# A change to a kernel

A Trainium2 kernel in raw Bass. Each change is traced through the code before it is run; then its result is given, and at the end why.

## The inputs

From the reference program:

~~~python
kernel_name = 'mk_early_fusion_d1_tok_img4096_r4_9c5c8c'
~~~

The reference program's inputs, by name, type and shape:

~~~text
x: float32 [16, 128, 64, 2]
txt: float32 [16, 77, 1024]
L0_tok_log_dt: float32 [128]
L0_tok_B: float32 [128, 64, 2]
L0_tok_inv_A_real: float32 [128, 64]
L0_tok_A_imag: float32 [128, 64]
L0_attn_Wqkv: float32 [1024, 1088]
L0_attn_Wo: float32 [1024, 1024]
L0_ffn_base_W: float32 [1024, 1024]
L0_ffn_base_b: float32 [1024]
L0_ffn_router_W: float32 [15, 1024]
L0_ffn_router_b: float32 [15]
L0_ffn_A: float32 [8, 16, 1024]
L0_ffn_B: float32 [8, 1024, 16]
L0_ffn_expert_map: int32 [15]
~~~

## The kernel

This version passes the check below. Parts that the changes do not touch are left out, as marked.

~~~python
import math
from contextlib import ExitStack
import numpy as np
import concourse.bass as bass
from concourse import mybir
F32, F32R, I32 = mybir.dt.float32, mybir.dt.float32r, mybir.dt.int32
ALU, ACT, AX = mybir.AluOpType, mybir.ActivationFunctionType, mybir.AxisListType
SEQS, CH, STATES = 16, 128, 64
TXT, DM = 77, 1024
S = CH + TXT
TOK = SEQS * S
HEADS, HD = 32, 32
KC = DM // 128
# ... lines 14 to 16 left out
AH = DM // 128
ROUND = 1.5 * 2.0 ** 23
TWO_PI = 6.28318
HCH = 16
MIX_STEPS = CH // HCH
QRING = 3
PAIRS = SEQS // 2
PT = 2 * S
# ... lines 25 to 28 left out
TILES = [(0, 0, CH), (0, CH, TXT), (1, 0, CH), (1, CH, TXT)]
# ... lines 30 to 41 left out
def wait_apart(eng, sem, count, met, met_count=1):
# ... lines 43 to 49 left out
    def __init__(self, eng, sem, base=0, met=None):
        self.eng, self.sem, self.base, self.n, self.met = eng, sem, base, 0, met
# ... lines 52 to 54 left out
    def wait(self, apart=False):
# ... lines 56 to 67 left out
def rsqrt_step(nc, k, y, v, t):
    if k == 0:
        return nc.vector.tensor_scalar(y.bitcast(I32), v.bitcast(I32), -0.5, RSQRT_GUESS, ALU.mult, ALU.add)
# ... lines 71 to 74 left out
    return nc.vector.scalar_tensor_tensor(out=y, in0=t, scalar=1.5, in1=y, op0=ALU.add, op1=ALU.mult)
# ... lines 76 to 78 left out
def exp_exact(nc, link, y, x, n, r):
    v = nc.vector
    link(v.tensor_scalar(n, x, 1.0 / math.log(2.0), ROUND, ALU.mult, ALU.add))
    link(v.tensor_scalar(n, n, ROUND, None, ALU.subtract))
    link(v.scalar_tensor_tensor(out=r, in0=n, scalar=-0.693359375, in1=x, op0=ALU.mult, op1=ALU.add))
    link(v.scalar_tensor_tensor(out=r, in0=n, scalar=0.693359375 - math.log(2.0), in1=r, op0=ALU.mult, op1=ALU.add))
    link(v.tensor_scalar(y, r, 1.0 / 5040, None, ALU.mult))
    for k in (6, 5, 4, 3, 2, 1):
        link(v.scalar_tensor_tensor(out=y, in0=y, scalar=1.0 / math.factorial(k), in1=r, op0=ALU.add, op1=ALU.mult))
    link(v.tensor_scalar(n.bitcast(I32), n, 2.0 ** 23, 127 * 2.0 ** 23, ALU.mult, ALU.add))
    link(v.scalar_tensor_tensor(out=y, in0=y, scalar=1.0, in1=n, op0=ALU.add, op1=ALU.mult))
def mixer_block(nc, ctx, io, W):
    def sb(name, shape, dt=F32):
        return ctx.enter_context(nc.sbuf_tensor(name, shape, dt))
    def sem(name):
# ... lines 94 to 108 stand in the diff
        else:
            home = W["ht"][:, 2 * half + step % 2, :]
        return home.rearrange("p (h b) -> p h b", h=HCH // 2)
    BANKS_STEP = HCH // 4
    HALF = HCH // 2
    ps = [ctx.enter_context(nc.psum_tensor(f"mix_ps{i}", [128, 4, 128], F32)) for i in range(BANKS_STEP)]
    arg = [ctx.enter_context(nc.psum_tensor(f"mix_arg{i}", [128, HALF, 128], F32)) for i in range(2)]
    par_loaded, steps_loaded, x_loaded = sem("par_loaded"), sem("steps_loaded"), sem("x_loaded")
    ident_loaded, txt_copied = sem("ident_loaded"), sem("txt_copied")
    w_loaded, wqkv_copied = [sem(f"w_loaded{i}") for i in range(3)], sem("wqkv_copied")
# ... lines 119 to 124 stand in the diff
    frac_ready, wave_ready = sem("frac_ready"), sem("wave_ready")
    q_ready, x2_ready, x_ready = sem("q_ready"), sem("x2_ready"), sem("x_ready")
    mix_done, y_copied = sem("mix_done"), sem("y_copied")
    y_stored, w2_copied = [sem("y_stored0"), sem("y_stored1")], sem("w2_copied")
    LDT_IAR, BRE, BIM, AIM = par[:, 0:2], par[:, 2], par[:, 3], par[:, 4]
    DT, ARE, RE, TURNS, DRE, DIM_ = (small[:, i] for i in range(6))
    early = X2[:, 1].rearrange("p h a c -> p (h a c)")[:, 0:10 * CH].rearrange("p (i h) -> p i h", h=CH)
    TH, F_D, SIN1, SIN2, T0, T1, T2, T3, INV, T4 = (early[:, i] for i in range(10))
    DT_ARE, PAIR0, PAIR1 = small[:, 0:2], early[:, 4:6], early[:, 6:8]
    G1, G2 = tab[:, 0], tab[:, 3]
    ROWS = 64
    splits = [X[:, 1].rearrange("p h a c -> p (h a c)")[:, i * MIX_STEPS * ROWS:(i + 1) * MIX_STEPS * ROWS]
              .rearrange("p (s r) -> p s r", r=ROWS) for i in range(2)]
    PIECES = KC + 1
    h_rows = io["h_dram"].rearrange("(c s) (a b) -> a c s b", s=S, b=128)
# ... lines 140 to 146 stand in the diff
    scratch = tab[:, 1].rearrange("p h a -> p (h a)")
    st = scratch[:, 0:24].rearrange("p (c a b) -> p c a b", c=2, a=2)
    mvt = scratch[:, 24:28].rearrange("p (c a) -> p c a", c=2)
    rs, rt, ve = (scratch[:, 28 + 2 * i:30 + 2 * i] for i in range(3))
    txt_done = sem("txt_done")
    with nc.Block() as block:
        @block.sync
# ... lines 154 to 161 stand in the diff
            for dst, name in ((xre, "x_re"), (xim, "x_im")):
                for half in halves:
                    sp.dma_start(dst[half], io[name]).then_inc(x_loaded, 16)
            sp.dma_start(io["wqkv_dram"], io["Wqkv"]).then_inc(wqkv_copied, 16)
            sp.dma_start(io["h_dram"].rearrange("(c s) d -> c s d", s=S)[:, CH:S, :], io["txt"]).then_inc(txt_copied, 16)
            for step in range(MIX_STEPS):
                if step == 0:
                    sp.wait_ge(wqkv_copied, 16)
                    for n in range(PIECES // 3):
                        cols = slice(3 * n * DM, (3 * n + 3) * DM)
                        sp.dma_start(W["wq_lo"][:, cols].bitcast(F32), io["wqkv_dram"][:, cols]).then_inc(w_loaded[n], 16)
                if step == 1:
                    for dst, name in (("base_dram", "base_WT"), ("arw_dram", "ARW")):
                        sp.dma_start(io[dst], io[name]).then_inc(w2_copied, 16)
                if step == FINE - 1:
                    sp.wait_ge(q_ready, 2 * FINE)
                    for c in range(2):
                        sp.dma_start(W["ht"][0:TXT, 2 * c + 1, :], io["txt"][c]).then_inc(W["h_loaded"][2 * c + 1], 16)
                sp.wait_ge(y_copied, BANKS_STEP * (step + 1))
                for a in range(AH if step < LAST else SP_LAST):
                    sp.dma_start(h_rows[a][:, step * HCH:(step + 1) * HCH, :], Y[a * SEQS:(a + 1) * SEQS, step % 2]).then_inc(y_stored[step % 2], 16)
            for q in y_stored:
                sp.wait_ge(q, STORED_STEP * MIX_STEPS // 2)
            for c in range(2):
                sp.dma_start(W["ht"][0:CH, 2 * c, :], io["h_dram"][c * S:c * S + CH, :]).then_inc(W["h_loaded"][2 * c], 16)
            sp.wait_ge(txt_copied, 16)
            sp.wait_ge(w2_copied, 32)
        @block.scalar
        def _(act):
            def half_of(x, half):
                return x[:, HALF * half:HALF * half + HALF, :]
            def round_turns(step, half):
# ... lines 194 to 200 stand in the diff
                nc.scalar.activation(q, q, ACT.Sin, scale=-TWO_PI).then_inc(wave_ready, 1)
            def magnitudes(step):
                for half in range(2):
                    act.wait_ge(re_done, 2 * step + half + 1)
                    if step == LAST:
                        act.wait_ge(x_ready, MIX_STEPS // 2)
                        act.wait_ge(x2_ready, MIX_STEPS // 2)
# ... lines 208 to 233 stand in the diff
            def hi_piece(k):
                act.wait_ge(w_loaded[k // 3], 16)
                nc.scalar.activation(piece(W["wq_hi"], k), piece(W["wq_lo"], k).bitcast(F32), ACT.Copy).then_inc(w_hi, 1)
            def copy_out(step, q):
                if q == 0 and step == 1:
                    act.wait_ge(tab_ready, 2)
                elif q == 0 and step >= 2:
                    act.wait_ge(y_stored[step % 2], STORED_STEP * (step // 2))
                act.wait_ge(mix_done, step * BANKS_STEP + q + 1)
                nc.scalar.activation(Y[:, step % 2, 4 * q:4 * q + 4, :], ps[q][:], ACT.Copy).then_inc(y_copied, 1)
# ... lines 244 to 251 left out
            for step in range(MIX_STEPS):
                more = step + 2 < MIX_STEPS
# ... lines 254 to 266 left out
            act.wait_ge(y_copied, BANKS_STEP * MIX_STEPS)
            for a in range(SP_LAST, AH):
                act.dma_start(h_rows[a][:, LAST * HCH:CH, :], Y[a * SEQS:(a + 1) * SEQS, LAST % 2]).then_inc(y_stored[LAST % 2], 16)
        @block.vector
        def _(dve):
            one = Chain(dve, chain)
            link, free = one.done, one.issued
            v = nc.vector
            free(v.memset(X[:, 1].rearrange("p h a c -> p (h a c)")[:, 0:2 * MIX_STEPS * ROWS], 0.0))
            dve.wait_ge(par_loaded, 16)
            exp_exact(nc, link, DT_ARE, LDT_IAR, PAIR0, PAIR1)
            link(v.tensor_scalar(ARE, ARE, -1.0, None, ALU.mult))
            v.tensor_tensor(RE, ARE, DT, ALU.mult).then_inc(re_ready, 1)
# ... lines 280 to 300 stand in the diff
            def fraction(step):
                for half in range(2):
                    hs = slice(HALF * half, HALF * half + HALF)
                    dve.wait_ge(rounded, 2 * step + half + 1)
                    q = Q[:, step % QRING, hs]
                    v.scalar_tensor_tensor(out=q, in0=q, scalar=ROUND, in1=arg[half][:], op0=ALU.subtract, op1=ALU.subtract).then_inc(frac_ready, 1)
            def inputs(step):
                hs = slice(step * HCH, (step + 1) * HCH)
                if step == 0:
                    one.wait()
                    dve.wait_ge(x_loaded, 16 * X_LOADS)
                if step == 1:
                    dve.wait_ge(split_turned, 2)
                if step >= 2:
                    dve.wait_ge(mix_done, (step - 1) * BANKS_STEP)
                dve.wait_ge(tab_ready, 1 if step < MIX_STEPS // 2 else 2)
                v.tensor_tensor(X[:, step % 2], xre[:, hs].unsqueeze(2).to_broadcast((128, HCH, AH, SEQS)),
                                G1[:, hs].unsqueeze(3).to_broadcast((128, HCH, AH, SEQS)), ALU.mult).then_inc(x_ready, 1)
                v.tensor_tensor(X2[:, step % 2], xim[:, hs].unsqueeze(2).to_broadcast((128, HCH, AH, SEQS)),
                                G2[:, hs].unsqueeze(3).to_broadcast((128, HCH, AH, SEQS)), ALU.mult).then_inc(x2_ready, 1)
            def waves(step):
                dve.wait_ge(wave_ready, step + 1)
                for half in range(2):
# ... lines 324 to 330 stand in the diff
            link(v.reciprocal(INV, T2))
            link(v.tensor_scalar(INV, INV, 2.0, None, ALU.mult))
# ... lines 333 to 341 stand in the diff
            link(v.tensor_tensor(T1, T1, SIN2, ALU.mult))
            free(v.tensor_tensor(T2, T0, ARE, ALU.mult))
            free(v.tensor_tensor(T3, T1, AIM, ALU.mult))
            free(v.tensor_tensor(TH, T1, ARE, ALU.mult))
            link(v.tensor_tensor(T4, T0, AIM, ALU.mult))
            free(v.tensor_tensor(T2, T2, T3, ALU.add))
            link(v.tensor_tensor(TH, TH, T4, ALU.subtract))
            free(v.tensor_tensor(T2, T2, INV, ALU.mult))
            link(v.tensor_tensor(T3, TH, INV, ALU.mult))
            free(v.tensor_tensor(T0, BRE, T2, ALU.mult))
            free(v.tensor_tensor(T1, BIM, T3, ALU.mult))
            free(v.tensor_tensor(TH, BRE, T3, ALU.mult))
            link(v.tensor_tensor(T4, BIM, T2, ALU.mult))
            free(v.tensor_tensor(DRE, T0, T1, ALU.subtract))
            link(v.tensor_tensor(DIM_, TH, T4, ALU.add))
            def tables(part, link, free):
                hs = slice(part * CH // 2, (part + 1) * CH // 2)
                t1, t2, t3 = tab[:, 1, hs], tab[:, 2, hs], tab[:, 3, hs]
                ta, tc, td, te = (Y[:, 1].rearrange("p h b -> p (h b)")[:, i * 512:(i + 1) * 512].rearrange("p (h a) -> p h a", a=AH) for i in range(4))
                dre, dim = (z[:, hs].unsqueeze(2).to_broadcast((128, CH // 2, AH)) for z in (DRE, DIM_))
                free(v.tensor_tensor(t1, t1, t3, ALU.mult))
                link(v.tensor_tensor(t2, t2, t3, ALU.mult))
                free(v.tensor_tensor(ta, dre, t1, ALU.mult))
                free(v.tensor_tensor(tc, dim, t2, ALU.mult))
                free(v.tensor_tensor(td, dre, t2, ALU.mult))
# ... lines 367 to 373 stand in the diff
            waves(0)
            tables(1, link, free)
            one.wait()
            for step in range(LAST):
                inputs(step + 1)
                if step + 2 < MIX_STEPS:
                    fraction(step + 2)
                waves(step + 1)
            for c in range(2):
                dve.wait_ge(W["h_loaded"][2 * c + 1], 16)
                x = W["ht"][0:TXT, 2 * c + 1, :]
                free(v.bn_stats(st[0:TXT, c, 0, :], x[:, 0:512]))
                link(v.bn_stats(st[0:TXT, c, 1, :], x[:, 512:1024]))
                link(v.bn_aggr(mvt[0:TXT, c, :], st[0:TXT, c].rearrange("p a b -> p (a b)")))
            link(v.tensor_scalar(ve[0:TXT], mvt[0:TXT, :, 1], EPS, None, ALU.add))
            for k in range(RSQRT_LINKS):
                link(rsqrt_step(nc, k, rs[0:TXT], ve[0:TXT], rt[0:TXT]))
            for c in range(2):
                x = W["ht"][0:TXT, 2 * c + 1, :]
                v.tensor_scalar(x, x, mvt[0:TXT, c, 0:1], rs[0:TXT, c:c + 1], ALU.subtract, ALU.mult).then_inc(txt_done, 1)
# ... lines 394 to 397 left out
        def _(pe):
            def powers(step, half, kind, done):
                rows = slice(step % 2 * ROWS, step % 2 * ROWS + ROWS)
                for i in range(2):
                    last = nc.tensor.matmul(arg[half][:, 4 * i:4 * i + 4, :], args_w[rows, kind, step // 2, :],
                                            steps_r[half][rows, i * 512:(i + 1) * 512], start=True, stop=True)
# ... lines 404 to 411 left out
            def mix(step, q):
                pe.wait_ge(q_ready, 2 * step + q // 2 + 1)
                if step >= 1:
                    pe.wait_ge(y_copied, BANKS_STEP * (step - 1) + q + 1)
                for j in range(4 * q, 4 * q + 4):
                    for x, first in ((X, True), (X2, False)):
                        last = nc.tensor.matmul(ps[q][:, j % 4, :], x[:, step % 2, j].rearrange("p a c -> p (a c)"),
                                                Q[:, step % QRING, j, :], start=first, stop=not first)
                last.then_inc(mix_done, 1)
            pe.wait_ge(ident_loaded, 16)
            for i in range(2):
                pe.wait_ge(split_ready, i + 1)
# ... lines 424 to 439 stand in the diff
                mix(step, 0)
                if step + 2 < MIX_STEPS:
                    for half in range(2):
                        turns(step + 2, half)
                for q in (1, 2):
                    mix(step, q)
                if step + 2 < MIX_STEPS:
                    for half in range(2):
                        decay(step + 2, half)
                mix(step, 3)
def attention_block(nc, ctx, io, W):
    def sb(name, shape, dt=F32):
        return ctx.enter_context(nc.sbuf_tensor(name, shape, dt))
    def pb(name, shape):
        return ctx.enter_context(nc.psum_tensor(name, shape, F32))
    def sem(name):
        return ctx.enter_context(nc.semaphore(name))
    ident = W["ident"]
    wq = [W["wq_hi"][:, 0:KC * DM].rearrange("p (k m) -> p k m", k=KC), W["wq_lo"][:, 0:KC * DM].rearrange("p (k m) -> p k m", k=KC)]
    wkv = [w[:, KC * DM:(KC + 1) * DM].rearrange("p (k m) -> p k m", k=KC) for w in (W["wq_hi"], W["wq_lo"])]
    ht = W["ht"]
    stats, mv = sb("stats", [128, 4, 2, 6]), sb("mv", [128, 4, 2])
    rstd, rtmp, veps = sb("rstd", [128, 4]), sb("rtmp", [128, 4]), sb("veps", [128, 4])
    xT = [sb("xT_hi", [128, KC, PT], F32R), sb("xT_lo", [128, KC, PT], F32R)]
    q_hi, q_lo = sb("q_hi", [128, 2, PT], F32R), sb("q_lo", [128, 2, PT], F32R)
    QR = 3 * HD + 4
    Qs = sb("Qs", [128, 2, GH, PT], F32R)
    Ks = sb("Ks", [128, 2, 2, S + 1], F32R)
    crow = sb("crow", [128, 16 + 4 * (S + 1)])
    vT = sb("vT", [128, PT])
    V0, V1 = sb("V0", [128, 2, HD]), sb("V1", [128, 2, HD])
    mask = sb("mask", [128, 2 * 128])
    P = sb("P", [128, 2, GH, CH + S])
    nmax, den, rden = (sb(n, [128, 2, 2, 2, 4]) for n in ("nmax", "den", "rden"))
    PTR = sb("PTR", [128, 2, GH, S + TXT])
    PT0, PT1 = PTR[:, :, :, 0:S], PTR[:, :, :, S:S + TXT]
    att = sb("att", [128, 2, 2, S])
# ... lines 477 to 509 left out
        at = (slot - LN_SLOT) % SLOTS * GH + i - after
        return LN_AT.index(at) if at in LN_AT else None
# ... lines 512 to 517 left out
    def last_in(banks, bank):
        return max(i for i in range(KC) if banks[i] == bank)
# ... lines 520 to 529 left out
    def wo_piece(last, slot, i, after=0):
        turn = GH * slot + i - after + (GH * SLOTS if last is None else 0)
        return SPLIT_AT.index(turn) if last in (True, None) and turn in SPLIT_AT else None
# ... lines 533 to 536 left out
    def out_half(slot, i, after=0):
        at = GH * slot + i - OUT_FROM - after
        return (at // KC, at % KC) if 0 <= at < HALVES * KC else (None, None)
    def part_of(w, n):
        if MAIN[n] == "kv":
            return w[:, KC * DM:(KC + 1) * DM].rearrange("p (k m) -> p k m", k=KC)
        j = MAIN[n][1]
        return w[:, 0:KC * DM].rearrange("p (k m) -> p k m", k=KC)[:, :, 128 * j:128 * j + 128]
    def wo_stage(n):
        return ht[:, n % WO_RING, :].rearrange("p (k m) -> p k m", k=KC)
    def half_of(x, half):
        return x[:, half * KC // 2:(half + 1) * KC // 2, :]
# ... lines 549 to 565 left out
    with nc.Block() as block:
        @block.sync
        def _(sp):
            def load_h(p, s):
                c, t0, n = TILES[s]
                r0 = p * PT + (c * S + t0)
                sp.dma_start(ht[0:n, s, :], io["h_dram"][bass.ds(r0, n), :]).then_inc(h_loaded[s], 16)
# ... lines 573 to 579 left out
            def store_att(p, j):
                g, b = j // 2, j % 2
                sp.wait_ge(att_copied, 8 * p + j + 1)
                dst = io["att_dram"].rearrange("(k p) t -> p k t", p=128)[:, 2 * g:2 * g + 2, bass.ds(p * PT + b * S, S)]
                sp.dma_start(dst, att[:, b, :, :]).then_inc(att_stored[b], 16)
# ... lines 585 to 595 left out
            def load_res(t):
                sp.dma_start(ht[:, RES_SLOT[t], :], io["h_dram"][t * 128:(t + 1) * 128, :]).then_inc(res_loaded[t], 16)
            def store_res(t):
                sp.wait_ge(half_read, 2 * t + 2)
                sp.dma_start(io["h_dram"][t * 128:(t + 1) * 128, :], ht[:, RES_SLOT[t], :]).then_inc(res_stored, 16)
# ... lines 601 to 641 left out
            sp.dma_start(crow[96:100, :], io["rows"]).then_inc(const_loaded, 16)
# ... lines 643 to 650 left out
        def _(pe):
            def scores(p, j, i):
# ... lines 653 to 662 left out
                bank, q = sc[i % 2], Qs[0:QR, g % 2, i, b * S:(b + 1) * S]
                nc.tensor.matmul(bank[:, 0:CH], q[:, 0:CH], Ks[0:QR, g // 2, b, 0:CH], start=True, stop=True)
                nc.tensor.matmul(bank[0:TXT, CH:CH + S + 1], q[:, CH:S], Ks[0:QR, g // 2, b, :],
                                 start=True, stop=True).then_inc(scores_done, 1)
            def turn(p, j, i):
# ... lines 668 to 670 left out
                bank, src = pt[i % 2], P[:, j % 2, i, :]
                nc.tensor.transpose(bank[:, 0:CH], src[:, 0:CH], ident[:])
                nc.tensor.transpose(bank[:, CH:S], src[0:TXT, CH:2 * CH], ident[0:TXT, 0:TXT])
                nc.tensor.transpose(bank[0:TXT, S:S + TXT], src[0:TXT, 2 * CH:CH + S],
                                    ident[0:TXT, 0:TXT]).then_inc(transposed, 1)
            def values(p, j):
# ... lines 677 to 681 left out
                for q in range(4):
                    rows = slice(32 * q, 32 * q + 32)
                    nc.tensor.matmul(o[rows, 0:2 * S], V0[:, b, :], PT0[:, j % 2, q:q + 5:4, :], start=True, stop=False)
                for q in range(4):
                    rows = slice(32 * q, 32 * q + 32)
                    last = nc.tensor.matmul(o[rows, 0:2 * S].rearrange("p (c t) -> p c t", c=2)[:, :, CH:S],
                                            V1[0:TXT, b, :], PT1[0:TXT, j % 2, q:q + 5:4, :], start=False, stop=True)
                last.then_inc(av_done, 1)
            def three(out, w, cols, i):
                for m, (a, x) in enumerate(((0, 0), (0, 1), (1, 0))):
# ... lines 692 to 773 left out
        def _(act):
            def exp_head(p, j, i):
                act.wait_ge(scores_biased, 64 * p + 8 * j + i + 1)
                for t, (rows, cols) in enumerate(((slice(0, CH), slice(0, CH)), (slice(0, TXT), slice(CH, CH + S)))):
                    at = (rows, j % 2, i // 4, t, slice(i % 4, i % 4 + 1))
                    last = nc.scalar.activation(P[rows, j % 2, i, cols], P[rows, j % 2, i, cols], ACT.Exp, scale=-1.0,
                                                bias=nmax[at], accum_out=den[at])
                last.then_inc(exp_done, 1)
            def a_hi(t):
# ... lines 783 to 785 left out
                nc.scalar.activation(aT[t % 2][0], W["at"][:, t % 2], ACT.Copy).then_inc(ta_hi, 1)
            def hi_ln(p, i):
                act.wait_ge(ln_turned, KC * p + i + 1)
                nc.scalar.activation(xT[0][:, i, :], pr[banks_of(p)[i]][:, 0:PT], ACT.Copy).then_inc(ln_hi, 1)
            def hi_part(p, slot):
                what, src = MAIN[slot], pr[MAIN_BANK[slot]]
                act.wait_ge(main_done, SLOTS * p + slot + 1)
                if what == "kv":
# ... lines 794 to 798 left out
                    nc.scalar.activation(vT[96:128, :], src[96:128, 0:PT], ACT.Copy).then_inc(main_hi, 1)
                else:
                    k = what[1]
                    wait_count(act, q_stacked[k % 2], 16 * STACKS * (4 * p + k // 2))
                    nc.scalar.activation(q_hi[:, k % 2, :], src[:, 0:PT], ACT.Copy, scale=-SCALE).then_inc(main_hi, 1)
            def body(p, first, last):
                for slot, main, sj, tj, aj in slots(p, first, last):
                    for i in range(GH):
# ... lines 807 to 816 left out
                        if k is not None:
                            act.wait_ge(wo_loaded[k // 2], 16)
                            nc.scalar.activation(half_of(part_of(W["wq_hi"], k // 2), k % 2), half_of(wo_stage(k // 2), k % 2),
                                                 ACT.Copy).then_inc(wo_hi, 1)
                        if last is None and GH * slot + i in A_HI_AT:
                            a_hi(A_HI_AT.index(GH * slot + i))
                        if i == 6 and aj is not None:
# ... lines 824 to 826 left out
                            nc.scalar.activation(att[:, j % 2].rearrange("p c t -> p (c t)"), av[:, 0:2 * S], ACT.Copy).then_inc(att_copied, 1)
# ... lines 828 to 834 left out
        def _(pool):
            def apply_ln(p, s):
# ... lines 837 to 840 left out
                nc.gpsimd.tensor_scalar(ht[0:n, s, :], ht[0:n, s, :], mv[0:n, s, 0:1], rstd[0:n, s:s + 1],
                                        ALU.subtract, ALU.mult).then_inc(xn_ready, 1)
# ... lines 843 to 861 left out
            nc.gpsimd.tensor_copy(Qs[96:100].rearrange("p s h t -> p (s h) t"),
                                  crow[96:100, 0:16].unsqueeze(2).to_broadcast((4, 16, PT))).then_inc(rows_ready, 1)
# ... lines 864 to 868 left out
        def _(dve):
# ... lines 870 to 884 left out
            def a_lo(t, half):
                dve.wait_ge(ta_hi, t + 1)
                v.tensor_tensor(half_of(aT[t % 2][1], half), half_of(W["at"][:, t % 2], half), half_of(aT[t % 2][0], half).bitcast(F32),
                                ALU.subtract).then_inc(ta_lo, 1)
            def add_half(half):
# ... lines 890 to 892 left out
                v.tensor_tensor(ht[:, RES_SLOT[t], cols], pr[half % BANKS][:, 0:512], ht[:, RES_SLOT[t], cols], ALU.add).then_inc(half_read, 1)
            def lo_ln(p, i):
                dve.wait_ge(ln_hi, KC * p + i + 1)
                v.tensor_tensor(xT[1][:, i, :], pr[banks_of(p)[i]][:, 0:PT], xT[0][:, i, :].bitcast(F32), ALU.subtract).then_inc(ln_read, 1)
            def lo_part(p, slot):
                what, src = MAIN[slot], pr[MAIN_BANK[slot]]
                dve.wait_ge(main_hi, SLOTS * p + slot + 1)
                if what == "kv":
                    rows = src[HD:2 * HD, 0:PT].rearrange("p (b t) -> p b t", b=2)
# ... lines 902 to 905 left out
                else:
                    k = what[1]
                    v.scalar_tensor_tensor(out=q_lo[:, k % 2, :], in0=src[:, 0:PT], scalar=-SCALE,
                                           in1=q_hi[:, k % 2, :].bitcast(F32), op0=ALU.mult, op1=ALU.subtract).then_inc(main_read, 1)
# ... lines 910 to 931 left out
            def ln_apply(p, s, link, tiles=1):
# ... lines 933 to 935 left out
                v.tensor_scalar(ht[0:n, s, :], ht[0:n, s, :], mv[0:n, s, 0:1], rstd[0:n, s:s + 1],
                                ALU.subtract, ALU.mult).then_inc(xn_ready, tiles)
            def body(p, first, last):
                link = Chain(dve, chain, CHAINS * (p + 1) - TEXT_CHAINS if last is False else 0, const_ready)
                for slot, main, sj, tj, aj in slots(p, first, last):
                    for i in range(GH):
# ... lines 942 to 953 left out
                        if k is not None:
                            dve.wait_ge(wo_hi, k + 1)
                            hi, lo = (half_of(part_of(W[w], k // 2), k % 2) for w in ("wq_hi", "wq_lo"))
                            v.tensor_tensor(lo, half_of(wo_stage(k // 2), k % 2), hi.bitcast(F32), ALU.subtract).then_inc(wo_lo, 1)
# ... lines 958 to 993 left out
def mlp_block(nc, ctx, io, W):
    def sb(name, shape, dt=F32):
        return ctx.enter_context(nc.sbuf_tensor(name, shape, dt))
    def pb(name):
        return ctx.enter_context(nc.psum_tensor(name, [128, 512], F32))
    def sem(name):
        return ctx.enter_context(nc.semaphore(name))
# ... lines 1001 to 1009 left out
        half = (k - KC) * KC // 2
# ... lines 1011 to 1019 left out
    base_b, rout_b = W["ht"][:, 3, :], sb("rout_b", [128, ROUTES])
    emap, emapf, sel_map = sb("emap", [128, ROUTES], I32), sb("emapf", [128, ROUTES]), sb("sel_map", [128, EXPERTS, ROUTES])
    at, a_loaded = W["at"], W["a_loaded"]
# ... lines 1023 to 1057 left out
    def rows(u, par):
# ... lines 1059 to 1063 left out
    with nc.Block() as block:
        @block.sync
        def _(sp):
# ... lines 1067 to 1069 left out
            def load_res(t, par, n):
                sp.dma_start(rows(t, par)[0:n, :], io["h_dram"][bass.ds(row0(t), n), :]).then_inc(r_loaded[par], 16)
# ... lines 1072 to 1080 left out
            def body(t, par, half_t, n, n1, n2):
# ... lines 1082 to 1090 left out
                sp.dma_start(io["out"][bass.ds(row0(t), n), :], rows(t, par)[0:n, :]).then_inc(out_stored[par], 16)
# ... lines 1092 to 1098 left out
        def _(pe):
            def three(bank, n, lhs, w, cols, K, start=True, stop=True, between=None, between_at=KC // 2, reopen=False):
                for k in range(K):
                    if k == between_at and between is not None:
                        between()
                    for m, (a, b) in enumerate(((0, 0), (0, 1), (1, 0))):
                        last = nc.tensor.matmul(bank[0:n, 0:cols.stop - cols.start], lhs[a][:, k, 0:n], w[b][:, k, cols],
# ... lines 1106 to 1111 left out
            def attn_out(t, par, n, between=None):
# ... lines 1113 to 1119 left out
                three(wo_ps[0], n, a, wo, slice(0, 512), KC, between=(lambda: pe.wait_ge(a_lo, 1)) if first else None)
                if between is not None:
                    between()
                three(wo_ps[1], n, a, wo, slice(512, 1024), KC).then_inc(wo_done, 1)
# ... lines 1124 to 1130 left out
            def body(t, par, half_t, n, n1, n2):
# ... lines 1132 to 1136 left out
                three(base_ps[0], n, xT, w2, slice(*CHUNKS[0]), KC, between=lambda: pe.wait_ge(xT_lo, 2 * t + 2)).then_inc(ar_done, 1)
# ... lines 1138 to 1146 left out
                three(base_ps[1], n, xT, w2, slice(*CHUNKS[1]), KC, stop=False)
                three(base_ps[2], n, xT, w2, slice(*CHUNKS[2]), KC, stop=False, between_at=TURN_AT, between=turns)
# ... lines 1149 to 1151 left out
                zz = [q[:, 0:n].unsqueeze(1) for q in zT]
                for i, (bank, (at_col, cols)) in enumerate(zip(base_ps, OUT_AT)):
                    three(bank[:, at_col:at_col + cols.stop - cols.start], n, zz, wB, cols, 1, start=False, reopen=(i == 0)).then_inc(base_done, 1)
# ... lines 1155 to 1160 left out
        def _(act):
            def x_hi(t, n):
                for half in range(2):
                    act.wait_ge(xT_done, 2 * t + half + 1)
                    src = x_ps[half][:, :].rearrange("p (q t) -> p q t", q=4)[:, :, 0:n]
                    nc.scalar.activation(xT[0][:, 4 * half:4 * half + 4, 0:n], src, ACT.Copy).then_inc(xT_hi, 1)
            def a_first(half, done):
                k = slice(half * KC // 2, (half + 1) * KC // 2)
                nc.scalar.activation(aT[0][:, 0, k, :], at[:, 0, k, :], ACT.Copy).then_inc(done, 1)
            def a_split(half_t, t, par, n):
                act.wait_ge(a_loaded[par], 16 * half_t + 16)
                wait_count(act, wo_done, t - 1)
                nc.scalar.activation(aT[0][:, par, :, 0:n], at[:, par, :, 0:n], ACT.Copy).then_inc(a_hi, 1)
            def body(t, par, half_t, n, n1, n2):
                act.wait_ge(logits_ready, t + 1)
                nc.scalar.activation(ex[0:n], lg[0:n], ACT.Exp, bias=nm[0:n, 0:1], accum_out=dn[0:n, 0:1]).then_inc(exp_ready, 1)
                act.wait_ge(zT_done, t + 1)
                nc.scalar.activation(zT[0][:, 0:n], z_ps[:, 0:n], ACT.Copy).then_inc(zT_hi, 1)
# ... lines 1179 to 1186 left out
            for k in range(PIECES):
                act.wait_ge(w_loaded[k], 16)
                nc.scalar.activation(w2_part(w_hi, k), raw(k), ACT.Copy).then_inc(hi_split, 1)
# ... lines 1190 to 1192 left out
        def _(pool):
            def add_bias(t, par, n):
                pool.wait_ge(x_ready, t + 1)
                nc.gpsimd.tensor_tensor(rows(t, par)[0:n, :], rows(t, par)[0:n, :], base_b[0:n, :], ALU.add).then_inc(biased, 1)
# ... lines 1197 to 1204 left out
        def _(dve):
            v = nc.vector
            def residual_ln(t, par, half_t, n, link):
                dve.wait_ge(r_loaded[par], 16 * half_t + 16)
                if attends(t):
                    dve.wait_ge(wo_done, t + 1)
                    link.done(v.tensor_tensor(h2[0:n, par, 0:512], wo_ps[0][0:n, :], h2[0:n, par, 0:512], ALU.add))
                    v.tensor_tensor(h2[0:n, par, 512:1024], wo_ps[1][0:n, :], h2[0:n, par, 512:1024], ALU.add).then_inc(wo_read, 1)
                    dve.wait_ge(wo_read, t + 1)
                x = rows(t, par)
# ... lines 1215 to 1217 left out
                link.done(v.tensor_scalar(veps[0:n], mv[0:n, 1:2], EPS, None, ALU.add))
                rsqrt_newton(nc, link.done, rstd[0:n], veps[0:n], rtmp[0:n])
                wait_count(dve, xT_done, 2 * t)
                v.tensor_scalar(xn[0:n, :], x[0:n, :], mv[0:n, 0:1], rstd[0:n, 0:1], ALU.subtract, ALU.mult).then_inc(x_ready, 1)
            def lo_first(half, ready, done):
                k = slice(half * KC // 2, (half + 1) * KC // 2)
                dve.wait_ge(ready, 1)
                v.tensor_tensor(aT[1][:, 0, k, :], at[:, 0, k, :], aT[0][:, 0, k, :].bitcast(F32), ALU.subtract).then_inc(done, 1)
            def att_lo(t, par, n):
                dve.wait_ge(a_hi, t + 1)
                v.tensor_tensor(aT[1][:, par, :, 0:n], at[:, par, :, 0:n], aT[0][:, par, :, 0:n].bitcast(F32), ALU.subtract).then_inc(a_lo, 1)
            def x_lo(t, n, half):
                dve.wait_ge(xT_hi, 2 * t + half + 1)
                src = x_ps[half][:, :].rearrange("p (q t) -> p q t", q=4)[:, :, 0:n]
                c = slice(4 * half, 4 * half + 4)
                v.tensor_tensor(xT[1][:, c, 0:n], src, xT[0][:, c, 0:n].bitcast(F32), ALU.subtract).then_inc(xT_lo, 1)
            def add_base(t, par, n, i):
                at_col, cols = OUT_AT[i]
                dve.wait_ge(base_done, 3 * t + i + 1)
                x = rows(t, par)[0:n, cols]
                return v.tensor_tensor(x, base_ps[i][0:n, at_col:at_col + cols.stop - cols.start], x, ALU.add)
            def router(t, n, link):
                dve.wait_ge(ar_done, t + 1)
                link.done(v.tensor_tensor(lg[0:n], ar_ps[0:n, ER:ER + ROUTES], rout_b[0:n], ALU.add), apart=True)
# ... lines 1242 to 1246 left out
                link.done(v.tensor_tensor(er[0:n], ex[0:n], er[0:n], ALU.subtract))
                link.done(v.tensor_tensor(wsel[0:n], er[0:n].unsqueeze(1).to_broadcast((n, EXPERTS, ROUTES)), sel_map[0:n], ALU.mult))
                link.done(v.tensor_reduce(w8[0:n], wsel[0:n], AX.X, ALU.add))
# ... lines 1250 to 1252 left out
                v.scalar_tensor_tensor(out=z[0:n].rearrange("p (e r) -> p e r", e=EXPERTS),
                                       in0=ar_ps[0:n, 0:ER].rearrange("p (e r) -> p e r", e=EXPERTS), scalar=rd[0:n, 0:1],
                                       in1=w8[0:n].unsqueeze(2).to_broadcast((n, EXPERTS, RANK)), op0=ALU.mult, op1=ALU.mult).then_inc(z_ready, 1)
            def body(t, par, half_t, n, n1, n2):
# ... lines 1257 to 1263 left out
                v.tensor_tensor(zT[1][:, 0:n], z_ps[:, 0:n], zT[0][:, 0:n].bitcast(F32), ALU.subtract).then_inc(zT_lo, 1)
# ... lines 1265 to 1280 left out
            for k in range(PIECES):
                dve.wait_ge(hi_split, k + 1)
                v.tensor_tensor(w2_part(w_lo, k), raw(k), w2_part(w_hi, k).bitcast(F32), ALU.subtract).then_inc(lo_split, 1)
# ... lines 1284 to 1293 left out
def build(nc, io):
    with ExitStack() as whole:
        W = {"ident": whole.enter_context(nc.sbuf_tensor("ident", [128, 128], F32))}
        W["ht"] = whole.enter_context(nc.sbuf_tensor("ht", [128, 4, DM], F32))
        W["h_loaded"] = [whole.enter_context(nc.semaphore(f"h_loaded{i}")) for i in range(4)]
        for n in ("wq_hi", "wq_lo"):
            W[n] = whole.enter_context(nc.sbuf_tensor(n, [128, (KC + 1) * DM], F32R))
        with ExitStack() as ctx:
            mixer_block(nc, ctx, io, W)
        W["at"] = whole.enter_context(nc.sbuf_tensor("at", [128, 2, KC, 128], F32))
        W["a_loaded"] = [whole.enter_context(nc.semaphore(f"a_loaded{i}")) for i in range(2)]
# ... lines 1305 to 1308 left out
def constants():
    f = np.float32
    base = 2.0 ** (-2.0 ** (-(math.log2(HEADS) - 3)))
    slopes = (base ** np.arange(1, HEADS + 1, dtype=np.float64)).astype(f)
    hi = (((slopes.view(np.uint32) + np.uint32(0x800)) & np.uint32(0xFFFFF000))).view(f)
    lo = slopes - hi
    rows = np.zeros((4, 16 + 4 * (S + 1)), f)
    for slot in range(2):
        for late in range(2):
            g = slot + 2 * late
            rows[2 * late, slot * GH:(slot + 1) * GH] = hi[g * GH:(g + 1) * GH]
            rows[2 * late + 1, slot * GH:(slot + 1) * GH] = lo[g * GH:(g + 1) * GH]
    pos = np.zeros((2, 2, S + 1), f)
    pos[:, :, :S] = -np.arange(S, dtype=f)
    zero = np.zeros_like(pos[0])
    for late in range(2):
# ... lines 1325 to 1342 stand in the diff
        "rows": rows,
    }
def kernel(**inputs):
    import concourse.bacc as bacc
    from concourse.bass_utils import run_bass_kernel_spmd
    g = {k: np.asarray(v) for k, v in inputs.items()}
    x, wqkv = g["x"], g["L0_attn_Wqkv"]
    arw = np.zeros((DM, 144), np.float32)
    arw[:, 0:ER] = g["L0_ffn_A"].reshape(ER, DM).T
    arw[:, ER:ER + ROUTES] = g["L0_ffn_router_W"].T
    laid = {
# ... lines 1354 to 1356 left out
        "par": np.concatenate([np.stack([np.broadcast_to(g["L0_tok_log_dt"], (64, CH)), g["L0_tok_inv_A_real"].T,
                                         g["L0_tok_B"][..., 0].T, g["L0_tok_B"][..., 1].T, g["L0_tok_A_imag"].T], 1)] * 2, 0),
        "Wqkv": np.concatenate([wqkv[:, 0:DM].reshape(KC, 128, KC, 4, HD).transpose(1, 0, 2, 4, 3).reshape(128, KC * DM),
                                wqkv[:, [*[DM + i % HD for i in range(3 * HD)], *range(DM + HD, DM + 2 * HD)]]
                                .reshape(KC, 128, 128).transpose(1, 0, 2).reshape(128, DM)], 1),
        "Wo": g["L0_attn_Wo"].reshape(KC, 128, KC, 128).transpose(2, 1, 0, 3),
# ... lines 1363 to 1365 left out
        "ARW": arw.reshape(KC, 128, 144).transpose(1, 0, 2),
        "BT": g["L0_ffn_B"].transpose(0, 2, 1).reshape(ER, DM),
# ... lines 1368 to 1371 left out
    arrays, io = {}, {}
    for name, a in laid.items():
        a = np.ascontiguousarray(a)
        arrays[f"in_{name}"] = a
        io[name] = nc.dram_tensor(f"in_{name}", a.shape, mybir.dt.from_np(a.dtype), kind="ExternalInput").ap()
    io["h_dram"] = nc.dram_tensor("h_dram", (TOK, DM), F32, kind="Internal").ap()
    io["att_dram"] = nc.dram_tensor("att_dram", (DM, TOK), F32, kind="Internal").ap()
    io["wqkv_dram"] = nc.dram_tensor("wqkv_dram", (128, (KC + 1) * DM), F32, kind="Internal").ap()
    io["base_dram"] = nc.dram_tensor("base_dram", (DM, DM), F32, kind="Internal").ap()
    io["arw_dram"] = nc.dram_tensor("arw_dram", (128, KC, ARW), F32, kind="Internal").ap()
    io["out"] = nc.dram_tensor("out_0", (TOK, DM), F32, kind="ExternalOutput").ap()
    build(nc, io)
    r = run_bass_kernel_spmd(nc, [arrays], core_ids=[0])
    return r.results[0]["out_0"].reshape(SEQS, S, DM)
~~~

## The check

Each version is built for the chip and then run in the instruction-level simulator with its race detector on. The run must end, and the outputs must be finite and agree with the reference within bounds. A version can fail by a data race, a semaphore race, a deadlock, NaN or inf, wrong values, a read of memory that it has not written, or a refusal by the build. The simulator fills memory that was never written with NaN and refuses most reads of bytes that still belong to an earlier tile.

## Change 1, to the kernel above

~~~diff
--- before.py
+++ after.py
@@ -94,15 +94,20 @@
         return ctx.enter_context(nc.semaphore(name))
     xre, xim = sb("xre", [128, CH, SEQS]), sb("xim", [128, CH, SEQS])
     par = sb("par", [128, 5, CH])
-    avals, phase = sb("avals", [128, AH]), sb("phase", [128, 7])
+    phase = sb("phase", [128, 4])
     small = sb("small", [128, 6, CH])
     tab = sb("tab", [128, 4, CH, AH])
     steps_raw = [W["ht"][:, 2 * i + 1, :] for i in range(2)]
     steps_r = [W["wq_hi"][:, (KC - 1 + i) * DM:(KC + i) * DM] for i in range(2)]
+    steps_a = sb("steps_a", [128, 2, HCH * AH], F32R)
     args_w = sb("args_w", [128, 2, MIX_STEPS // 2, 128], F32R)
     Q = sb("Q", [128, QRING, HCH, 128])
     X, X2 = sb("X", [128, 2, HCH, AH, SEQS]), sb("X2", [128, 2, HCH, AH, SEQS])
     Y = sb("Y", [128, 2, HCH, 128])
+    def tab_half(i, j):
+        return tab[:, i].rearrange("p h a -> p (h a)")[:, j * 512:(j + 1) * 512]
+    def tab_bank(k):
+        return ps[k][:].rearrange("p s c -> p (s c)")
     def mag_b(step, half):
         if step == MIX_STEPS - 1:
             home = (xre, xim)[half][:, 0:CH // 2, :].rearrange("p h c -> p (h c)")
@@ -119,6 +124,7 @@
     w_hi, w_lo = sem("w_hi"), sem("w_lo")
     chain, mag_ready = sem("mix_dve_chain"), sem("mag_ready")
     table_loaded, table_ready, split_ready, split_turned, args_ready = (sem(n) for n in ("table_loaded", "table_ready", "split_ready", "split_turned", "args_ready"))
+    tab_args, tab_rounded, tab_decay = sem("tab_args"), sem("tab_rounded"), sem("tab_decay")
     turns_done, rounded, re_done = sem("turns_done"), sem("rounded"), sem("re_done")
     re_ready, tanh_ready, base_turns = sem("re_ready"), sem("tanh_ready"), sem("base_turns")
     ph_ready, sin_ready, tab_ready = sem("ph_ready"), sem("sin_ready"), sem("tab_ready")
@@ -140,7 +146,8 @@
     def piece(dst, k):
         return dst[:, k * DM:(k + 1) * DM]
     STORED_STEP = 16 * AH
-    STEPS_LOADS, X_LOADS = 2, 4
+    X_LOADS = 4
+    PHASES, COARSE = 3, 2 * HCH * AH
     LAST = MIX_STEPS - 1
     FINE = LAST - 1
     SP_LAST = 5
@@ -154,8 +161,8 @@
         def _(sp):
             halves = (slice(0, 64), slice(64, 128))
             sp.dma_start(par[:], io["par"]).then_inc(par_loaded, 16)
-            for dst, name in ((avals, "avals"), (phase, "phase")):
-                sp.dma_start(dst[:], io[name]).then_inc(steps_loaded, 16)
+            sp.dma_start(phase[:], io["phase"]).then_inc(steps_loaded, 16)
+            sp.dma_start(W["ht"][:, 0, 0:COARSE], io["steps"][:, 2 * DM:2 * DM + COARSE]).then_inc(table_loaded, 16)
             for i in range(2):
                 sp.dma_start(steps_raw[i], io["steps"][:, i * DM:(i + 1) * DM]).then_inc(table_loaded, 16)
             sp.dma_start(W["ident"][:], io["ident"]).then_inc(ident_loaded, 16)
@@ -194,7 +201,7 @@
                 act.wait_ge(turns_done, 2 * step + half + 1)
                 if step >= QRING:
                     act.wait_ge(mix_done, (step - QRING + 1) * BANKS_STEP)
-                nc.scalar.activation(half_of(Q[:, step % QRING], half), arg[half][:], ACT.Identity, bias=phase[:, 6:7]).then_inc(rounded, 1)
+                nc.scalar.activation(half_of(Q[:, step % QRING], half), arg[half][:], ACT.Identity, bias=phase[:, 3:4]).then_inc(rounded, 1)
             def wave(step):
                 q = Q[:, step % QRING]
                 act.wait_ge(frac_ready, 2 * step + 2)
@@ -208,26 +215,32 @@
                     elif step >= 2:
                         act.wait_ge(q_ready, 2 * (step - 2) + half + 1)
                     nc.scalar.activation(mag_b(step, half), arg[half][:], ACT.Exp).then_inc(mag_ready, 1)
-            act.wait_ge(table_loaded, 32)
+            act.wait_ge(table_loaded, 48)
+            nc.scalar.activation(steps_a[:].rearrange("p i c -> p (i c)"), W["ht"][:, 0, 0:COARSE], ACT.Copy).then_inc(table_ready, 1)
             for i in range(2):
                 nc.scalar.activation(steps_r[i], steps_raw[i], ACT.Copy).then_inc(table_ready, 1)
+            act.wait_ge(re_ready, 1)
+            nc.scalar.activation(TH, RE, ACT.Tanh, scale=0.5).then_inc(tanh_ready, 1)
             for i in range(2):
                 act.wait_ge(split_turned, i + 1)
                 nc.scalar.activation(args_w[:, i], ps[i][:], ACT.Copy).then_inc(args_ready, 1)
-            act.wait_ge(steps_loaded, 16 * STEPS_LOADS)
+            act.wait_ge(tab_args, 1)
+            for j in range(2):
+                nc.scalar.activation(tab_half(3, j), tab_bank(j), ACT.Exp).then_inc(tab_decay, 1)
+            act.wait_ge(steps_loaded, 16)
             for half in range(2):
                 round_turns(0, half)
-            act.wait_ge(re_ready, 1)
-            nc.scalar.activation(TH, RE, ACT.Tanh, scale=0.5).then_inc(tanh_ready, 1)
+            for n, i in enumerate((2, 1)):
+                act.wait_ge(tab_args, 2 + n)
+                for j in range(2):
+                    nc.scalar.activation(tab_half(i, j), tab_bank(2 * (i - 1) + j), ACT.Identity, bias=phase[:, 3:4]).then_inc(tab_rounded, 1)
             act.wait_ge(ph_ready, 1)
             nc.scalar.activation(SIN1, F_D, ACT.Sin, scale=-TWO_PI / 2).then_inc(sin_ready, 1)
             nc.scalar.activation(SIN2, F_D, ACT.Sin, scale=-TWO_PI).then_inc(sin_ready, 1)
-            for i in (1, 2):
-                act.wait_ge(ph_ready, 1 + i)
-                nc.scalar.activation(tab[:, i], tab[:, i], ACT.Sin, scale=-TWO_PI, bias=phase[:, 2 * i + 1:2 * i + 2]).then_inc(sin_ready, 1)
+            for n, i in enumerate((2, 1)):
+                act.wait_ge(ph_ready, 3 + 2 * n)
+                nc.scalar.activation(tab[:, i], tab[:, i], ACT.Sin, scale=-TWO_PI).then_inc(sin_ready, 1)
             wave(0)
-            act.wait_ge(ph_ready, 4)
-            nc.scalar.activation(tab[:, 3], tab[:, 3], ACT.Exp).then_inc(sin_ready, 1)
             magnitudes(0)
             for half in range(2):
                 round_turns(1, half)
@@ -280,21 +293,15 @@
             link(v.tensor_tensor(TURNS, AIM, DT, ALU.mult))
             v.tensor_scalar(TURNS, TURNS, 1.0 / (2.0 * math.pi), None, ALU.mult).then_inc(base_turns, 1)
             dve.wait_ge(base_turns, 1)
-            dve.wait_ge(steps_loaded, 16 * STEPS_LOADS)
+            dve.wait_ge(steps_loaded, 16)
             dve.wait_ge(re_ready, 1)
-            free(v.tensor_copy(splits[0][:, :, 2 * HCH:2 * HCH + 1], phase[:, 0:1].unsqueeze(1).to_broadcast((128, MIX_STEPS, 1))))
+            free(v.tensor_copy(splits[0][:, :, 2 * HCH:2 * HCH + PHASES], phase[:, 0:PHASES].unsqueeze(1).to_broadcast((128, MIX_STEPS, PHASES))))
             for of, z in zip(splits, (TURNS, RE)):
                 z = z.rearrange("p (s h) -> p s h", h=HCH)
                 link(v.tensor_copy(of[:, :, 0:HCH].bitcast(F32R), z))
                 v.tensor_tensor(of[:, :, HCH:2 * HCH], z, of[:, :, 0:HCH], ALU.subtract).then_inc(split_ready, 1)
             link(v.tensor_scalar(F_D, TURNS, ROUND, None, ALU.add))
             v.scalar_tensor_tensor(out=F_D, in0=F_D, scalar=ROUND, in1=TURNS, op0=ALU.subtract, op1=ALU.subtract).then_inc(ph_ready, 1)
-            tb, ab = TURNS.unsqueeze(2).to_broadcast((128, CH, AH)), avals[:].unsqueeze(1).to_broadcast((128, CH, AH))
-            link(v.tensor_tensor(tab[:, 0], tb, ab, ALU.mult))
-            for i in (1, 2):
-                link(v.tensor_scalar(tab[:, i], tab[:, 0], phase[:, 2 * i:2 * i + 1], ROUND, ALU.add, ALU.add))
-                v.scalar_tensor_tensor(out=tab[:, i], in0=tab[:, i], scalar=ROUND, in1=tab[:, 0], op0=ALU.subtract, op1=ALU.subtract).then_inc(ph_ready, 1)
-            v.tensor_tensor(tab[:, 3], RE.unsqueeze(2).to_broadcast((128, CH, AH)), ab, ALU.mult).then_inc(ph_ready, 1)
             def lo_piece(k):
                 dve.wait_ge(w_hi, k + 1)
                 v.tensor_tensor(piece(W["wq_lo"], k), piece(W["wq_lo"], k).bitcast(F32), piece(W["wq_hi"], k).bitcast(F32), ALU.subtract).then_inc(w_lo, 1)
@@ -324,7 +331,6 @@
                     hs = slice(HALF * half, HALF * half + HALF)
                     dve.wait_ge(mag_ready, 2 * step + half + 1)
                     v.tensor_tensor(Q[:, step % QRING, hs], Q[:, step % QRING, hs], mag_b(step, half), ALU.mult).then_inc(q_ready, 1)
-            fraction(0)
             free(v.tensor_tensor(T2, ARE, ARE, ALU.mult))
             link(v.tensor_tensor(T3, AIM, AIM, ALU.mult))
             link(v.tensor_tensor(T2, T2, T3, ALU.add))
@@ -333,9 +339,15 @@
             dve.wait_ge(tanh_ready, 1)
             link(v.tensor_scalar(T0, TH, -1.0, 1.0, ALU.mult, ALU.add))
             link(v.reciprocal(T0, T0))
+            link(v.scalar_tensor_tensor(out=T0, in0=TH, scalar=2.0, in1=T0, op0=ALU.mult, op1=ALU.mult))
+            fraction(0)
+            for n, i in enumerate((2, 1)):
+                for j in range(2):
+                    dve.wait_ge(tab_rounded, 2 * n + j + 1)
+                    v.scalar_tensor_tensor(out=tab_half(i, j), in0=tab_half(i, j), scalar=ROUND, in1=tab_bank(2 * (i - 1) + j),
+                                           op0=ALU.subtract, op1=ALU.subtract).then_inc(ph_ready, 1)
             dve.wait_ge(sin_ready, 2)
             free(v.tensor_tensor(T2, SIN1, SIN1, ALU.mult))
-            link(v.scalar_tensor_tensor(out=T0, in0=TH, scalar=2.0, in1=T0, op0=ALU.mult, op1=ALU.mult))
             link(v.tensor_scalar(T1, T0, 1.0, None, ALU.add))
             link(v.scalar_tensor_tensor(out=T2, in0=T2, scalar=-2.0, in1=T1, op0=ALU.mult, op1=ALU.mult))
             free(v.tensor_tensor(T0, T0, T2, ALU.add))
@@ -367,7 +379,8 @@
                 link(v.tensor_tensor(te, dim, t1, ALU.mult))
                 free(v.tensor_tensor(G1[:, hs], ta, tc, ALU.subtract))
                 v.scalar_tensor_tensor(out=G2[:, hs], in0=td, scalar=-1.0, in1=te, op0=ALU.mult, op1=ALU.subtract).then_inc(tab_ready, 1)
-            dve.wait_ge(sin_ready, 5)
+            dve.wait_ge(sin_ready, 4)
+            dve.wait_ge(tab_decay, 2)
             tables(0, link, free)
             fraction(1)
             inputs(0)
@@ -424,16 +437,28 @@
                 for k in range(MIX_STEPS // 2):
                     last = nc.tensor.transpose(ps[i][:, k, :], splits[i][:, 2 * k:2 * k + 2, :].rearrange("p s r -> p (s r)"), W["ident"][:])
                 last.then_inc(split_turned, 1)
+            def coarse(kind, i, bank):
+                for step in range(MIX_STEPS):
+                    rows = slice(step % 2 * ROWS, step % 2 * ROWS + ROWS)
+                    last = nc.tensor.matmul(ps[bank + step // 4][:, step % 4, :], args_w[rows, kind, step // 2, :], steps_a[rows, i, :],
+                                            start=True, stop=True)
+                last.then_inc(tab_args, 1)
             pe.wait_ge(args_ready, 2)
-            pe.wait_ge(table_ready, 2)
+            pe.wait_ge(table_ready, 1)
+            coarse(1, 0, 0)
+            pe.wait_ge(table_ready, 3)
             for half in range(2):
                 turns(0, half)
+            coarse(0, 1, 2)
+            pe.wait_ge(tab_decay, 2)
+            coarse(0, 0, 0)
             for half in range(2):
                 decay(0, half)
             for half in range(2):
                 turns(1, half)
             for half in range(2):
                 decay(1, half)
+            pe.wait_ge(ph_ready, 5)
             for step in range(MIX_STEPS):
                 pe.wait_ge(x_ready, step + 1)
                 pe.wait_ge(x2_ready, step + 1)
@@ -1325,18 +1350,19 @@
         both = np.stack([pos[0] if late == 0 else zero, pos[0] if late == 1 else zero])
         rows[2 * late:2 * late + 2, 16:] = both.reshape(-1)
     k, p = np.arange(256)[None, :] - 128, np.arange(128)[:, None]
-    steps = np.zeros((2, 64, HCH, 128), f)
+    steps, coarse = np.zeros((2, 64, HCH, 128), f), np.zeros((2, 64, 2, HCH, AH), f)
     for h in range(HCH):
         steps[:, h, h] = steps[:, HCH + h, h] = np.arange(128, dtype=f)
+        coarse[:, h, :, h] = coarse[:, HCH + h, :, h] = 128 * np.arange(AH, dtype=f)
     steps[:, 2 * HCH] = 1
-    phase = np.zeros((128, 7), f)
-    phase[:, 6] = ROUND
+    for i in range(2):
+        coarse[:, 2 * HCH + 1 + i, i] = 1
+    phase = np.zeros((128, 4), f)
     for i, (top, low) in enumerate(((0.25, 0), (0.25, 0.5), (0, 0.25))):
-        phase[0:64, 2 * i], phase[64:128, 2 * i] = top, low
-        phase[:, 2 * i + 1] = phase[:, 2 * i] * TWO_PI
+        phase[0:64, i], phase[64:128, i] = top, low
+    phase[:, 3] = ROUND
     return {
-        "steps": steps.reshape(128, HCH * 128),
-        "avals": np.broadcast_to(128 * np.arange(AH, dtype=f), (128, AH)).copy(),
+        "steps": np.concatenate([steps.reshape(128, HCH * 128), coarse.reshape(128, 2 * HCH * AH)], 1),
         "phase": phase,
         "ident": np.eye(128, dtype=f),
         "mask": np.where(k > p, f(1e30), f(0)).astype(f),
~~~

### Trace

1. Hunks, in order.
- Buffers: `avals` goes, `phase` shrinks to [128,4], `steps_a` [128,2,128] F32R is new; helpers `tab_half(i, j)` and `tab_bank(k)` are added.
- Semaphores: `tab_args`, `tab_rounded`, `tab_decay` are new. Constants: `STEPS_LOADS` goes, `PHASES=3`, `COARSE=256`.
- Sync: one `phase` load on `steps_loaded`, one more load into `ht[:, 0, 0:256]` on `table_loaded` (now 48).
- Scalar: copy to `steps_a`, Tanh earlier, Exp of `tab_half(3, j)` from PSUM, Identity rounding of tab 2 then 1, Sin without bias.
- Vector: three phase columns, old table products gone, `fraction(0)` later, four new `ph_ready` steps, waits `sin_ready` 4 and `tab_decay` 2.
- Tensor: `coarse(kind, i, bank)` three times over `ps[0..3]`, plus waits.
- Host: `steps` is [128, 2304], `phase` has four columns.

2. Space. Whole-kernel buffers: ident 512, ht 16384, wq pair 73728, giving 90624 bytes. Mixer: xre and xim 16384, par 2560, phase 16, small 3072, tab 16384, steps_a 1024, args_w 4096, Q 24576, X and X2 32768, Y 16384, giving 117264. The sum is 207888 against about 212,800 (about 208 KiB), so about 4,900 bytes stay free even after small padding.

3. Are the table values right? Row r of a 64-row group in `args_w` is: 0..15 high parts, 16..31 low parts, 32..34 the phases. `coarse` has 128*a at rows h and 16+h, row 32 zero, and one at row 33+i. Kind 0, i=0 thus adds phase pair (0.25, 0.5), the former `phase[:,2]` of tab 1; i=1 adds (0, 0.25), the former `phase[:,4]` of tab 2. For kind 1 the rows 32 and up of `splits[1]` are from the memset, so zero. Column h*8+a of step s lands at flat 128*(s%4)+8h+a of bank s//4, which is `tab_half(., s//4)`. The argument now includes the phase, so `round(x) - x` with scale -2*pi and no bias gives the same sine. 128*a is short in bits and survives F32R, and hi/lo keep the turns accurate. Values agree.

4. First reads. `steps_a` is written after `table_loaded` 48, and the tensor engine's first `coarse` waits `table_ready` 1; `steps_r` readers wait 3. `ht[:, 0]` is next written by `mag_b(0, 0)`, after `re_done`, which follows `table_ready`. `phase[:, 3:4]` holds ROUND, and `steps_loaded` 16 is the whole single load. `phase[:, 0:PHASES]` is read after the same wait.

5. PSUM reuse between engines.
- Transposes fill `ps[0]`, `ps[1]`; scalar copies them; `args_ready` 2 precedes `coarse(1, 0, 0)` into the same banks.
- Scalar Exp waits `tab_args` 1 and gives `tab_decay` 2, which the tensor engine awaits before `coarse(0, 0, 0)`.
- `coarse(0, 1, 2)` uses fresh banks 2, 3 (`tab_args` 2). Scalar rounds bank 2+j, then vector reads that bank at `tab_rounded` 1, 2; banks 0, 1 follow at `tab_args` 3 and `tab_rounded` 3, 4.
- Scalar on bank 3 while vector reads bank 2 is two banks. `mix(0, 0)` waits `ph_ready` 5, which is F_D plus four subtracts.
No two different engines meet in a bank.

6. Could it deadlock? After `table_ready` 3, tensor reaches `coarse(0, 0, 0)` needing only `tab_decay`; scalar gives that before `round_turns(0)`. `fraction(0)` needs `rounded` 2 and `tanh_ready`, both available. The four new vector steps need `tab_args` 3, issued before `decay(0)`. Scalar then posts `sin_ready` 1, 2 at `ph_ready` 1, tab 2 at 3, tab 1 at 5; vector asks 2 only after posting 5, and later 4. `fraction(1)` needs magnitudes(0) and turns(1), which are ahead of it on their queues. The waits inside `turns` and `decay` are left out; nothing printed closes a cycle.

7. Vector chain. The moved T0 product is linked, T1 = T0 + 1 is linked after the free T2 square, so T2's next reader waits for both. `tables(0)` reads tab 3 after `tab_decay` 2 and tabs 1, 2 after `sin_ready` 4. The `scalar_tensor_tensor` takes one PSUM input, which is legal.

8. Are the matmuls inside one `coarse` safe against each other? `rows = slice(step % 2 * ROWS, ...)` with ROWS 64. Trip 0 uses partitions 0-63 and writes `ps[bank][:, 0, :]`; trip 1 uses partitions 64-127 and writes `ps[bank][:, 1, :]`, same bank, all four quadrants. Trips 2 and 3 repeat this, 4 to 7 do it in the next bank. There is no wait between trips; only the last has an increment. K=64 at start partitions 0 and 64 are different row tiles. The Trainium skill's PSUM page says that different row tiles may not access one PSUM bank at the same time, that software must order them, and that two such TensorE writes into one bank and quadrant raise a collision at four or more fp32 columns. Here each writes 128 columns.

9. Does in-order completion save it? The TensorE page says matmuls of different row groups run concurrently, starting about 4 ns apart, while completing in program order. Order of completion does not stop the overlap of writes. In contrast `powers` keeps one row group for both its matmuls and each goes to its own bank of `arg[half]`; parity changes there with a change of step. So the alternation within a bank with no wait between is new with `coarse`.

10. `start=True` clears only bits and no product accumulates, so the other slots' data remain; this adds no fault.

11. Weighing. Values, counts, space and cross-engine order all close. The remaining place is the unordered pair of row tiles in `ps[0]`, first met in `coarse(1, 0, 0)` at trips 0 and 1, present on every schedule. The expected failure is a PSUM bank conflict; the doubt is whether the simulator's detector checks two writes of the same engine in this way.

Verdict before the run: it fails with a data race (chance of passing: 42 in 100).

### Result

The version failed with a data race.

~~~text
PsumBankConflict: PSUM bank conflict (core 0): PE WRITE(mix_ps0) and the earlier PE WRITE(mix_ps0) both use PSUM bank 0, partitions 0-31, and nothing orders them: the earlier instruction is PE instruction #9 and engine PE is only synchronized with PE instructions through #8. PSUM collision: two Tensor Engine matmuls from different row tiles (stationary operands at SBUF partitions 0 and 64, tiling mode 64x128) write the same PSUM bank quadrant (partitions 0-127 and 0-127) without ordering. The PE array runs different row tiles of one tiling mode concurrently; on trn2 this is NRT error 1004 (PSUM_COLLISION) at 4 or more fp32 columns per matmul and silently wrong sums at 1-2 columns.
Prior Instruction I-673 :  PE Matmult wait:S[table_ready]>=1 out=[dt.float32@mix_ps0_set:[[512, 128], [1, 128]]] in=[dt.float32r@steps_a_set:[[256, 64], [1, 128]], dt.float32r@args_w_set+512:[[1024, 64], [1, 128]]] start_tensor_calc=True stop_tensor_calc=True tile_size=(64, 128) tile_position=(0, 0) 
Current Instruction I-674 :  PE Matmult out=[dt.float32@mix_ps0_set+128:[[512, 128], [1, 128]]] in=[dt.float32r@steps_a_set+16384:[[256, 64], [1, 128]], dt.float32r@args_w_set+66048:[[1024, 64], [1, 128]]] start_tensor_calc=True stop_tensor_calc=True tile_size=(64, 128) tile_position=(64, 0) 
~~~

## Trying a fix

Step 8 already found this fault. I-673 is trip 0 of `coarse(1, 0, 0)`, tile position (0, 0), and I-674 is trip 1, position (64, 0). Both write `mix_ps0`, bank 0, with no wait. Each call needs its two parities separated by a completion wait.

~~~diff
--- before.py
+++ after.py
@@ -125,5 +125,5 @@
     chain, mag_ready = sem("mix_dve_chain"), sem("mag_ready")
     table_loaded, table_ready, split_ready, split_turned, args_ready = (sem(n) for n in ("table_loaded", "table_ready", "split_ready", "split_turned", "args_ready"))
-    tab_args, tab_rounded, tab_decay = sem("tab_args"), sem("tab_rounded"), sem("tab_decay")
+    tab_args, tab_rounded, tab_decay, tab_even = sem("tab_args"), sem("tab_rounded"), sem("tab_decay"), sem("tab_even")
     turns_done, rounded, re_done = sem("turns_done"), sem("rounded"), sem("re_done")
     re_ready, tanh_ready, base_turns = sem("re_ready"), sem("tanh_ready"), sem("base_turns")
@@ -438,19 +438,23 @@
                     last = nc.tensor.transpose(ps[i][:, k, :], splits[i][:, 2 * k:2 * k + 2, :].rearrange("p s r -> p (s r)"), W["ident"][:])
                 last.then_inc(split_turned, 1)
-            def coarse(kind, i, bank):
-                for step in range(MIX_STEPS):
-                    rows = slice(step % 2 * ROWS, step % 2 * ROWS + ROWS)
-                    last = nc.tensor.matmul(ps[bank + step // 4][:, step % 4, :], args_w[rows, kind, step // 2, :], steps_a[rows, i, :],
-                                            start=True, stop=True)
+            def coarse(kind, i, bank, turn):
+                for odd in range(2):
+                    rows = slice(odd * ROWS, odd * ROWS + ROWS)
+                    for step in range(odd, MIX_STEPS, 2):
+                        last = nc.tensor.matmul(ps[bank + step // 4][:, step % 4, :], args_w[rows, kind, step // 2, :], steps_a[rows, i, :],
+                                                start=True, stop=True)
+                    if odd == 0:
+                        last.then_inc(tab_even, 1)
+                        pe.wait_ge(tab_even, turn)
                 last.then_inc(tab_args, 1)
             pe.wait_ge(args_ready, 2)
             pe.wait_ge(table_ready, 1)
-            coarse(1, 0, 0)
+            coarse(1, 0, 0, 1)
             pe.wait_ge(table_ready, 3)
             for half in range(2):
                 turns(0, half)
-            coarse(0, 1, 2)
+            coarse(0, 1, 2, 2)
             pe.wait_ge(tab_decay, 2)
-            coarse(0, 0, 0)
+            coarse(0, 0, 0, 3)
             for half in range(2):
                 decay(0, half)
~~~

Steps 0, 2, 4, 6 use one row tile; the wait on `tab_even` holds 1, 3, 5, 7 until they complete. Calls 1 and 2 use different banks, and call 3 follows `tab_decay` 2. `tab_even` counts 1, 2, 3 match the call order, and its setter precedes each wait, so it cannot deadlock. `tab_args` still counts one per call. The remaining risk is one more semaphore, or a later fault that this stop hid. Chance of passing: 88 in 100.

The patched version passed the check.

The run confirms that one completion wait per `coarse` call is enough for the simulator; the patched version was not run on a chip. The patch cures the fault, and the rest of the change stays. It gives up the overlap of even and odd trips, also across the call's two banks. The wait is needed because both parities of a call write each of its banks; a layout that gave each parity its own bank would not need it.

## Why change 1 failed

The deciding rule stands on the Trainium skill's PSUM page: software must keep different row tiles from writing one bank at the same time, and disjoint columns do not help. Before the change these lines had no such matmuls, because the Vector engine formed the table arguments in SBUF. The later parity changes inside a bank are likely conflicts too; the message names one pair.

The fault is real on a chip too: that page records error 1004 for writes this wide.

The trace in hindsight. The forecast before the run was right. Steps 8 and 9 decided it, and both hold. The result settles the doubt of step 11: the checker does compare two PE writes by row tile. Step 6 rested partly on left-out waits inside `turns` and `decay`; the patched version keeps those calls and the other semaphores, adds `tab_even`, and ran to the end, so no deadlock arises there in the simulator.

To carry over. When added matmuls alternate between SBUF row groups with K below 128, map each matmul to its PSUM bank and check that two row tiles of one tiling mode never write the same bank and quadrant without a wait for completion or an explicit drain between them, even at disjoint columns.
